# A change to a kernel

A Trainium2 kernel in raw Bass. Each change is traced through the code before it is run; then its result is given, and at the end why.

## The inputs

From the reference program:

~~~python
kernel_name = 'mk_flamingo_gated_d2_seqx_r4_9b6004'
~~~

The reference program's inputs, by name, type and shape:

~~~text
x: float32 [8, 256, 512]
ctx_2048: float32 [8, 256, 512]
g_xattn: float32 [2]
g_ffn: float32 [2]
L0_xattn_q_w: float32 [512, 512]
L0_xattn_q_b: float32 [512]
L0_xattn_k_w: float32 [512, 512]
L0_xattn_k_b: float32 [512]
L0_xattn_v_w: float32 [512, 512]
L0_xattn_v_b: float32 [512]
L0_xattn_k_img_w: float32 [512, 512]
L0_xattn_k_img_b: float32 [512]
L0_xattn_v_img_w: float32 [512, 512]
L0_xattn_v_img_b: float32 [512]
L0_xattn_o_w: float32 [512, 512]
L0_xattn_o_b: float32 [512]
L0_xattn_norm_q_w: float32 [512]
L0_xattn_norm_k_w: float32 [512]
L0_xattn_norm_k_img_w: float32 [512]
L0_ffn_w_gate: float32 [2048, 512]
L0_ffn_w_up: float32 [2048, 512]
L0_ffn_w_down: float32 [512, 2048]
L0_ffn_ln_weight: float32 [2048]
L1_xattn_Wq: float32 [512, 2048]
L1_xattn_Wk: float32 [512, 2048]
L1_xattn_Wv: float32 [512, 2048]
L1_xattn_Wo: float32 [2048, 512]
L1_ffn_ln1_w: float32 [512]
L1_ffn_ln2_w: float32 [512]
L1_ffn_kv_d_w: float32 [512, 128]
L1_ffn_q_d_w: float32 [512, 128]
L1_ffn_k_u_w: float32 [128, 256]
L1_ffn_v_u_w: float32 [128, 512]
L1_ffn_q_u_w: float32 [128, 256]
L1_ffn_rope_k_w: float32 [512, 256]
L1_ffn_rope_q_w: float32 [128, 256]
L1_ffn_o_w: float32 [512, 512]
L1_ffn_sh_gate: float32 [512, 256]
L1_ffn_sh_up: float32 [512, 256]
L1_ffn_sh_down: float32 [256, 512]
L1_ffn_r_gate: float32 [7, 512, 256]
L1_ffn_r_up: float32 [7, 512, 256]
L1_ffn_r_down: float32 [7, 256, 512]
L1_ffn_router_w: float32 [512, 7]
L1_ffn_router_b: float32 [7]
~~~

## The kernel

This version passes the check below. Parts that the changes do not touch are left out, as marked.

~~~python
from contextlib import ExitStack
import numpy as np
import concourse.bass as bass
from concourse import mybir
F32 = mybir.dt.float32
F32R = mybir.dt.float32r
BF16 = mybir.dt.bfloat16
ALU = mybir.AluOpType
AF = mybir.ActivationFunctionType
AX = mybir.AxisListType
WORDS = 53208
# ... lines 12 to 18 stand in the diff
        self.sem, self.val, self.at, self.lag = sem, val, at, lag
def flat(marks):
# ... lines 21 to 25 left out
class Queue:
    def __init__(self, sem, lag=0.0):
        self.sem, self.n, self.seen, self.todo, self.clock, self.lag, self.table = sem, 0, {}, [], 0.0, lag, None
    def wait(self, *after):
        last = {}
        for m in flat(after):
            if id(m.sem) not in last or last[id(m.sem)].val < m.val:
                last[id(m.sem)] = m
        for m in last.values():
            if self.seen.get(id(m.sem), 0) < m.val:
# ... lines 36 to 40 left out
        self.table = op.table or self.table
# ... lines 42 to 57 left out
class Op:
    def __init__(self, queue, length, emits, after, slot=None, flight=None, quiet=False, table=None):
        self.quiet, self.table = quiet, table
        self.queue, self.length, self.emits, self.slot, self.flight = queue, length, emits, slot, flight
        self.after = list(flat(after))
        self.ready = max([m.at + m.lag for m in self.after], default=0.0)
    def start(self):
        load = 1300.0 if self.table and self.table != self.queue.table else 0.0
        return max(self.queue.clock, self.ready) + load
    def now(self):
        return self.queue.put(self)
class Slot:
    def __init__(self, sem):
        self.sem, self.n = sem, 0
class Plan:
    def __init__(self):
        self.later, self.jobs = [], []
    def add(self, due, job, held=True, early=0.0):
# ... lines 76 to 114 left out
    def __init__(self, core, start, end):
        self.core, self.free, self.waiting, self.asked = core, [(start, end, [])], [], 0
    def find(self, words, low, high):
        best = None
        for i, (start, end, marks) in enumerate(self.free):
# ... lines 120 to 132 left out
    def take(self, words, due, low=0, high=WORDS):
# ... lines 134 to 145 left out
        _, begin, marks = found[0]
        rest = []
# ... lines 148 to 152 left out
        self.free = rest
        return begin, marks
    def give(self, begin, words, marks):
        self.free = sorted([*self.free, (begin, begin + words, list(flat(marks)))], key=lambda f: f[0])
class Ring:
    def __init__(self, items=(), marks=(), uses=None, memory=None):
        self.free, self.turn, self.left, self.memory, self.places = [(i, list(marks)) for i in items], 0, uses, memory, {}
    def add(self, item, places, marks):
        self.places[id(item)] = places
        self.back(item, marks)
    def take(self, turn=None, readers=1):
# ... lines 164 to 167 left out
        self.free = [f for f in self.free if f is not best]
# ... lines 169 to 185 left out
    def __init__(self, ring, item, free, readers):
        self.ring, self.item, self.free, self.readers, self.ends = ring, item, free, readers, []
    def done(self, *marks):
        self.ends += marks
        self.readers -= 1
        assert self.readers >= 0
        if not self.readers:
            self.ring.back(self.item, self.ends)
class Core:
    def __init__(self, nc, stack):
# ... lines 196 to 201 left out
        self.bank = [stack.enter_context(nc.psum_tensor(f"bank{i}", [128, 512], F32)) for i in range(8)]
        self.base = (nc.sbuf_base + 31) // 32 * 32
        stack.enter_context(nc.sbuf_tensor("memory", [128, WORDS], F32))
# ... lines 205 to 217 left out
    def new(self, shape, dt=F32):
        at = self.top
        self.top += self.words(shape, dt)
        assert self.top <= FIXED, self.top
        return self.tile(shape, dt, at)
    def ring(self, plan, due, uses, count, *specs, slots=0, step=0.0, within=(0, WORDS)):
        ring = Ring(uses=uses, memory=self.memory)
        for i in range(count):
            plan.add(due + i * step, self.grow(ring, due + i * step, specs, slots, within), held=False)
        return ring
    def grow(self, ring, due, specs, slots, within):
        item, places, free = [], [], []
# ... lines 230 to 239 left out
    def fixed(self, count, *specs):
        items = [tuple(self.new(*s) for s in specs) for _ in range(count)]
        return Ring([i[0] if len(i) == 1 else i for i in items])
    def sem(self, name):
        return self.stack.enter_context(self.nc.semaphore(name))
    def slots(self, n):
        self.names += n
        return [Slot(self.sem(f"dma{self.names - i}")) for i in range(n)]
    def engines_done(self):
        return [q.last() for q in (self.pe, self.act, self.dve, self.pool)]
    def arrival(self, start, n):
        self.bus = max(self.bus, start) + n / 360.0
        return self.bus + 910.0
    def load(self, slot, out, in_, *after):
        n = 4 * out.free_size() * out.partition_size()
        return Op(self.sp, 475.0, [lambda e: e.dma_start(out, in_)], after, slot, lambda now: self.arrival(now + 650.0, n))
    store = load
    def copy(self, out, in_, *after, scale=1.0, func=AF.Copy, bias=None, accum=None):
        more = {k: v for k, v in (("bias", bias), ("accum_out", accum)) if v is not None}
        return Op(self.act, 45.0 + 0.86 * out.free_size() + (95.0 if accum is not None else 0.0) + (100.0 if bias is not None else 0.0)
                  + (0.0 if isinstance(scale, float) else 85.0),
                  [lambda e: e.activation(out, in_, func, scale=scale, **more)], after, table=func if func in TABLES else None)
    def move(self, pairs, *after):
        act = [lambda e, o=o, i=i: e.activation(o, i, AF.Copy) for o, i in pairs]
        dve = [lambda e, o=o, i=i: e.tensor_copy(o, i) for o, i in pairs]
        return (Op(self.act, sum(45.0 + 0.86 * o.free_size() for o, _ in pairs), act, after),
                Op(self.dve, sum(70.0 + 1.05 * o.free_size() for o, _ in pairs), dve, after))
    def both(self, out, a, b, op, *after):
        return Op(self.dve, 70.0 + 1.05 * out.free_size(), [lambda e: e.tensor_tensor(out, a, b, op)], after)
    def join(self, out, a, b, op, *after):
        return self.both(out, a, b, op, *after), self.pool_both(out, a, b, op, *after)
    def scalars(self, out, a, s0, s1, op0, op1, *after, fast=False):
        more = () if op1 is None else (op1,)
        return Op(self.dve, 70.0 + (0.55 if fast else 1.1) * out.free_size() + 52.0 * sum(not isinstance(s, (float, type(None))) for s in (s0, s1)),
                  [lambda e: e.tensor_scalar(out, a, s0, s1, op0, *more)], after)
    def fused(self, out, a, s, b, op0, op1, *after):
        return Op(self.dve, 90.0 + 1.1 * out.free_size(),
                  [lambda e: e.scalar_tensor_tensor(out, a, s, b, op0, op1)], after)
    def reduce(self, out, in_, op, *after, **more):
        return Op(self.dve, 70.0 + 1.05 * in_.free_size(), [lambda e: e.tensor_reduce(out, in_, AX.X, op, **more)], after)
# ... lines 280 to 286 left out
    def op(self, queue, length, emit, *after):
        return Op(queue, length, [emit], after)
    def turns(self, pairs, ident, *after):
        emits = [lambda e, o=o, i=i: e.transpose(o, i, ident) for o, i in pairs]
        cols = sum(i.free_size() for _, i in pairs)
        return Op(self.pe, 0.86 * cols if ident.dtype == F32 else 5.0 * len(pairs) + 0.42 * sum(o.free_size() for o, _ in pairs), emits, after)
    def products(self, parts, *after):
        emits = [lambda e, p=p: e.matmul(p[0], p[1], p[2], start=p[3], stop=p[4]) for p in parts]
        return Op(self.pe, sum(0.5 * p[2].free_size() if p[1].dtype == F32 else 2.5 + 0.417 * max(p[2].free_size(), 192) for p in parts), emits, after)
def f32(ap):
    return ap.bitcast(F32)
def mm3(core, out, pairs, his, los, free, first=True, last=True, piece=4):
    hh = [[out, lh, rh, False, False] for lh, ll, rh, rl in pairs]
    rest = [[out, l, r, False, False] for lh, ll, rh, rl in pairs for l, r in ((lh, rl), (ll, rh))]
# ... lines 301 to 307 left out
def split(core, hi, lo, src, *after, near=False):
# ... lines 309 to 312 left out
    rest = core.join if near else core.both
    l = yield rest(lo, src, f32(hi), ALU.subtract, h, *after)
    return h, l
def split_in(core, hi, lo, src, load, piece, free):
    m = yield load
    his, los = [], []
    for i in range(0, hi.free_size(), piece):
        c = slice(i, min(i + piece, hi.free_size()))
        h, l = yield from split(core, hi[:, c], lo[:, c], src[:, c], m, free, near=True)
# ... lines 322 to 327 stand in the diff
    def __init__(self, core, A):
# ... lines 329 to 335 stand in the diff
        self.idb = core.new([128, 128], BF16)
        self.banks = Ring(range(8))
        graw = core.new([128, 4])
# ... lines 339 to 341 left out
        self.mhalf_ready = core.op(dve, 70.0, lambda e: e.memset(self.mhalf, -0.5)).now()
        zero = core.op(dve, 100.0, lambda e: e.memset(self.ident, 1.0)).now()
        one = core.op(pool, 300.0, lambda e: e.affine_select(
# ... lines 345 to 351 stand in the diff
        self.st, self.mv, self.ve, self.rs = t[:, 0:6], t[:, 6:8], t[:, 8:9], t[:, 9:10]
def layernorm(core, C, S, x, y, x_ready, free, eps=1e-5):
# ... lines 354 to 358 left out
    m = yield core.scalars(y, x, s.mv[:, 0:1], s.rs, ALU.subtract, ALU.mult, r, free, fast=True)
# ... lines 360 to 376 stand in the diff
        self.sums, self.sum_ready, self.rb_ready = {}, {}, {}
        self.d_loan, self.d_ready, self.s_ready, self.v_ready, self.o_ready, self.pt_ready = {}, {}, {}, {}, {}, {}
    def parts(self, b, n, t, x, done):
        core = self.core
# ... lines 381 to 395 left out
        core = self.core
        half = pair // 4
        slot = yield from self.s.take(8 * b + pair, 2)
        marks = []
# ... lines 400 to 423 left out
        core, C, n = self.core, self.C, 16 * b + h
# ... lines 425 to 432 left out
        slot, ready = self.s_ready[b, h // 2]
        bank = yield from self.banks.take()
        B = core.bank[bank.item]
# ... lines 436 to 459 left out
        pt = yield from self.pt.take(n)
        bank = yield from self.banks.take()
        B = core.bank[bank.item]
# ... lines 463 to 470 left out
        core, C = self.core, self.C
# ... lines 472 to 474 left out
        pts = [self.pt_ready[n + j] for j in range(4)]
        bank = yield from self.banks.take()
        B = core.bank[bank.item]
# ... lines 478 to 488 left out
        rb, rb_ready = self.rb_ready[4 * b + g]
# ... lines 490 to 492 left out
        bs = yield from self.bs.take(4 * b + g)
# ... lines 494 to 510 left out
        rb = yield from self.rb.take(g)
# ... lines 512 to 515 left out
def phase_a(core, C, A, plan, at, x_in, x_out, x_ready):
    pe, act, dve, pool = core.pe, core.act, core.dve, core.pool
    banks = C.banks
    def ring(when, uses, count, *specs, slots=0):
        return core.ring(plan, at(when), uses, count, *specs, slots=slots)
    W = {n: ring(-60 + i, 1, 1, ([128, 2048], F32R), ([128, 2048], F32R, F32), slots=1) for i, n in enumerate("qkvo")}
    raws = ring(-60, 16, 2, ([128, 512], F32), slots=1)
    xs = ring(-60, 16, 2, ([128, 512], F32), slots=1)
    ys = ring(-60, 34, 3, ([128, 512], F32))
# ... lines 525 to 528 left out
    H = Heads32(core, C, plan, at)
# ... lines 530 to 532 left out
    consts = core.slots(4)
    ready = {}
# ... lines 535 to 537 left out
        E0, (BIAS, SEL) = y1.item, bias.item
        rows = []
        for i, n in enumerate(("q_b", "q_b", "k_b", "k_b")):
            rows.append((yield core.load(consts[i], E0[32 * i:32 * i + 1, :], A[n], y1.free)))
        zero = []
# ... lines 543 to 547 left out
        his = []
        for r in (0, 32, 64, 96):
            his.append((yield core.copy(BIAS[r:r + 1, :], E0[r:r + 1, :], rows, zero)))
        los = []
# ... lines 552 to 569 left out
        hi, lo, raw, slot = w.item
        load = core.load(slot, raw, A["w" + n].rearrange("p k n -> p (k n)"), w.free)
        his, los = yield from split_in(core, hi, lo, raw, load, 512, w.free)
# ... lines 573 to 575 left out
        X, slot = x.item
# ... lines 577 to 580 left out
        bank = yield from banks.take()
        B = core.bank[bank.item]
# ... lines 583 to 591 left out
        r, slot = raw.item
# ... lines 593 to 596 left out
    def project(b, n, t):
        src = ("ln" if n == "q" else "ctx", b, t)
# ... lines 599 to 602 left out
        bank = yield from banks.take()
        B = core.bank[bank.item]
# ... lines 605 to 608 left out
        if n != "v":
            yield lambda: "bias" in ready
            bias, marks = ready["bias"]
            BIAS, SEL = bias.item
# ... lines 613 to 617 left out
        bank, m = yield from project(b, n, t)
        ps = core.bank[bank.item][:, :]
# ... lines 620 to 637 left out
        bank, m = yield from project(b, "v", t)
# ... lines 639 to 641 left out
        X, slot, _ = x.item
# ... lines 643 to 655 left out
        bank = yield from banks.take()
        B = core.bank[bank.item]
# ... lines 658 to 663 left out
        X, _, slot = x.item
# ... lines 665 to 690 left out
    def __init__(self, core, C, A, plan, due, step):
        self.core, self.C = core, C
        self.T = core.nc.dram_tensor("ternary", (3, 128, 16, 512), BF16, kind="Internal").ap()
        self.raws = core.ring(plan, due, 99, 2, ([128, 512], F32), slots=1)
        self.outs = core.ring(plan, due, 48, 2, ([128, 512], BF16), slots=1)
        self.stored, self.factor, self.sums, self.scale = {}, {}, {i: [] for i in range(3)}, {}
        src = [A[n].rearrange("p a b -> p (a b)").rearrange("p (j n) -> p j n", n=512) for n in ("w_gate", "w_up", "w_down")]
        for n in range(96):
            i, j = n // 16 % 3, n % 16
            plan.add(due + n * step, (self.magnitude if n < 48 else self.convert)(src[i], i, j), held=False)
        for i in range(3):
            plan.add(due + (16 * i + 16) * step, self.mean(i), held=False)
    def magnitude(self, src, i, j):
        core, C = self.core, self.C
        raw = yield from self.raws.take()
        r, slot = raw.item
# ... lines 707 to 711 left out
        core, C = self.core, self.C
# ... lines 713 to 717 left out
        bank = yield from C.banks.take()
        B = core.bank[bank.item]
# ... lines 720 to 723 left out
        self.scale[i] = yield core.op(core.dve, 70.0, lambda e: e.reciprocal(C.scale[:, i:i + 1], C.mean[:, i:i + 1]), w)
        self.factor[i] = yield core.scalars(C.mean[:, i:i + 1], C.mean[:, i:i + 1], 1.0 / 127, None, ALU.mult, None, self.scale[i])
    def convert(self, src, i, j):
        core, C = self.core, self.C
# ... lines 728 to 730 left out
        r, slot = raw.item
        t, st = out.item
# ... lines 733 to 742 left out
    banks = C.banks
    def ring(when, uses, count, *specs, slots=0, step=0.0):
        return core.ring(plan, at(when), uses, count, *specs, slots=slots, step=at(step) - at(0.0))
    T = {(i, j): ring(-3.0 + 0.01 * i, 1, 1, ([128, 4, 512], BF16)) for i in range(3) for j in range(4)}
    xs = ring(-4.0, 16, 16, ([128, 512], F32), slots=1, step=0.25)
    ys = ring(-4.0, 16, 2, ([128, 512], F32))
    yb = ring(-3.9, 16, 2, ([128, 512], BF16))
    xq = ring(-3.9, 16, 2, ([128, 512], BF16))
    sg = ring(-2.0, 64, 3, ([128, 512], F32))
# ... lines 752 to 754 left out
    hb = ring(-0.9, 16, 2, ([128, 2048], BF16), step=0.1)
    hq = ring(-0.8, 16, 2, ([128, 2048], BF16), step=0.1)
    small = core.fixed(4, ([128, 16], F32))
    stats = Ring([Stats(core) for _ in range(2)])
    ld_w, ld_t = core.slots(1), core.slots(12)
    ready = {}
# ... lines 761 to 771 left out
        bank = yield from banks.take()
        B = core.bank[bank.item][:, :].bitcast(BF16)[:, 0:128 * n]
# ... lines 774 to 780 left out
        X, slot = x.item
        m = yield core.load(slot, X, x_in[t * 128:(t + 1) * 128, :], x.free, x_ready[t])
        st = yield from stats.take(t)
        Y = yield from ys.take(t)
        sm = yield from small.take(t, 1)
        S, y, fr = sm.item, Y.item, sm.free
# ... lines 787 to 806 left out
        S, h = sm.item, ready["h", t]
# ... lines 808 to 830 left out
        u, S, fr, hl = ready["u", t], sm.item, sm.free, ready["h", t]
# ... lines 832 to 891 left out
def phase_c(core, C, A, plan, at, x_kept, x_out, x_ready):
    SCALE = float(128) ** -0.5
    banks = C.banks
    def ring(when, uses, count, *specs, slots=0, step=0.0):
        return core.ring(plan, at(when), uses, count, *specs, slots=slots, step=at(step) - at(0.0))
# ... lines 897 to 899 left out
    HALVES = [([128, 512], F32R), ([128, 512], F32R, F32)] * 4
# ... lines 901 to 1055 left out
    def project(i, t):
# ... lines 1057 to 1067 left out
        x, xm = x_kept[2 * b + t]
# ... lines 1069 to 1093 left out
def phase_d(core, C, A, plan, at, x_in, x_ready, h_out, out, h_ready, out_ready, sh):
    act, dve, pool = core.act, core.dve, core.pool
    banks = C.banks
    SCALE = -float(32) ** -0.5
    def ring(when, uses, count, *specs, slots=0, within=(PLACE_E, WORDS - SIZE_E)):
        return core.ring(plan, at(when), uses, count, *specs, slots=slots, within=within)
    def pairs(when, uses, count, shape, **more):
# ... lines 1101 to 1114 stand in the diff
    fs = ring(-20, 32, 3, ([128, 16, 32], F32), **soon)
    ras = ring(-20, 32, 2, ([128, 16, 16], F32), ([128, 16, 16], F32), **soon)
    MASK = core.new([128, 256])
# ... lines 1118 to 1126 stand in the diff
    ROT = core.new([128, 2, 2, 16])
# ... lines 1128 to 1134 stand in the diff
        m = yield core.load(consts[0], l1.item, A["ln1"].partition_broadcast(128), l1.free)
        ready["l1"] = l1, m
        ready["rot"] = yield core.load(consts[1], ROT, A["rot"])
        m = yield core.load(consts[3], RWR, A["router_w"].rearrange("p k n -> p (k n)"))
        ready["rw"] = yield from split(core, *RW, RWR, m)
        ready["rb"] = yield core.load(consts[4], RB, A["router_b"].partition_broadcast(128))
    def late():
# ... lines 1142 to 1149 stand in the diff
        m = yield core.load(consts[2], l2.item, A["ln2"].partition_broadcast(128), l2.free)
        ready["l2"] = l2, m
    def weights(n):
        w = yield from W[n].take(None, 8 if n in ("kvd", "qd") else 16)
        both, raw, slot = w.item
        load = core.load(slot, raw[:, 1], A[{"gu": "sh_gu", "dn": "sh_d"}.get(n, n)].rearrange("p k n -> p (k n)"), w.free)
        his, los = yield from split_in(core, both[:, 0], both[:, 1], raw[:, 1], load, 512, w.free)
# ... lines 1157 to 1159 left out
    def times(out, n, lhs, marks, free, swap=False):
        yield lambda: ("w", n) in ready
        w, wh, wl = ready["w", n]
        his, los = marks
# ... lines 1164 to 1264 left out
    def finish(b, t):
        rows = slice(b * 256 + t * 128, b * 256 + (t + 1) * 128)
        yield lambda: all((b, g) in H.o_ready for g in range(4)) and ("w", "ow") in ready and "l2" in ready
        x = yield from xrs.take(2 * b + t)
        X, slot, st = x.item
        xm = yield core.load(slot, X, x_in[rows, :], x.free, x_ready[2 * b + t])
# ... lines 1271 to 1282 left out
        d = yield core.fused(X, Y.item, C.gate[:, 3:4], X, ALU.mult, ALU.add, h, xm, C.gate_ready)
        Z, slot = z.item
        l2, lm = ready["l2"]
# ... lines 1286 to 1292 stand in the diff
        else:
            sx = yield core.store(st, out[rows, :], X, d)
# ... lines 1295 to 1314 left out
    def shared(b, t):
        rows = slice(b * 256 + t * 128, b * 256 + (t + 1) * 128)
        yield lambda: ("ht", b, t) in ready
        (ht, h, l), (x, xm) = ready["ht", b, t], ready["x", b, t]
        bank = yield from banks.take()
        B = core.bank[bank.item]
        m = yield from times(B[:, :], "gu", [[p[:, k * 128:(k + 1) * 128] for p in ht.item] for k in range(4)], (h, l), bank.free)
# ... lines 1322 to 1329 stand in the diff
        B = core.bank[bank.item]
        m = yield core.turns([(B[:, k * 128:(k + 1) * 128], S[:, k * 128:(k + 1) * 128]) for k in range(2)], C.ident, g, bank.free)
        sg.done(m)
        h, l = yield from split(core, *hs.item, B[:, 0:256], m, hs.free)
        bank.done(l)
        bank = yield from banks.take()
        B = core.bank[bank.item]
# ... lines 1337 to 1343 stand in the diff
        out_ready[2 * b + t] = s
    plan.add(at(-29), constants())
    plan.add(at(5), late())
    for b in range(8):
# ... lines 1348 to 1361 left out
        for g in range(4):
            plan.add(at(w + 4 * g + 3.4), H.invert(4 * b + g))
            plan.add(at(w + 4 * g + 3.5), H.group(b, g))
# ... lines 1365 to 1370 stand in the diff
    I32, U32 = mybir.dt.int32, mybir.dt.uint32
    banks = C.banks
    def ring(when, uses, count, *specs, slots=0):
        return core.ring(plan, at(when), uses, count, *specs, slots=slots, within=(0, PLACE_E))
    def pairs(when, uses, count, shape):
# ... lines 1376 to 1397 stand in the diff
        _, free = yield from core.memory.take(SIZE_E, due, at, at + SIZE_E)
        his, los = [], []
        for i, (src, o, n) in enumerate(((A["r_gu"][x], 0, 2048), (A["r_d"][x], 4096, 1024))):
            raw, o = core.tile([128, n], F32, at + o + n), x * SIZE_E + o
            load = core.load(ld_w[2 * x + i], raw, src.rearrange("p k n -> p (k n)"), free)
# ... lines 1403 to 1406 left out
    def products(out, lhs, at, off, n, first, last, *after):
        def rhs(o):
            if at:
                return WE[:, bass.ds(at["at"] + o, 512)]
            w = sh["gu" if o < 4096 else "dn"][0].item[0].rearrange("p i n -> p (i n)")
            return w[:, o % 4096:o % 4096 + 512]
# ... lines 1413 to 1419 stand in the diff
        if tile is not None:
            yield Op(core.pe, 250.0, [lambda e: where.update(at=e.value_load(EXP[0:1, tile:tile + 1], min_val=0, max_val=6 * SIZE_E))],
# ... lines 1422 to 1428 stand in the diff
        hb = yield from hs.take()
        bank = yield from banks.take()
        B = core.bank[bank.item]
        lh, ll = ([p[:, k * 128:(k + 1) * 128] for k in range(4)] for p in xt.item)
        yield products(B[:, :], lh, where, 0, 4, True, False, h, his, bank.free)
# ... lines 1434 to 1441 stand in the diff
        bank = yield from banks.take()
        B = core.bank[bank.item]
# ... lines 1444 to 1454 left out
        return bank, m
    def shared(T):
# ... lines 1457 to 1470 stand in the diff
        out_ready[T] = s
    def routed(s):
# ... lines 1473 to 1486 stand in the diff
        a = yield Op(pool, 1040.0, [lambda e: e.indirect_dma_start(
            out, bass.IndirectOffsetOnAxis(ids, 0), o.item[0], None, compute_op=ALU.add)], [y, before], added, lambda now: core.arrival(now + 1300.0, 2 ** 18))
        o.done(a)
# ... lines 1490 to 1499 stand in the diff
        one = yield core.op(pool, 100.0, lambda e: e.memset(LOW, 1.0))
        low = yield core.op(pool, 200.0, lambda e: e.affine_select(
# ... lines 1502 to 1504 left out
        u = yield core.op(pool, 200.0, lambda e: e.affine_select(
            U, U, [[1, 128]], ALU.is_gt, 0.0, base=0, channel_multiplier=-1), u1)
        nth = []
# ... lines 1508 to 1537 stand in the diff
            for s in shape:
                n *= s
            at_.append(at_[-1] + n)
# ... lines 1541 to 1547 stand in the diff
        pj, pe = bcast(PR, 2, [128, 2, 7, 7]), bcast(PR, 3, [128, 2, 7, 7])
        g = yield core.both(GT, pj, pe, ALU.is_gt, p, free)
# ... lines 1550 to 1564 left out
        q = yield core.both(Q, SEL, bcast(V.rearrange("p t x -> p (t x)"), 1, [128, 2, 14]), ALU.mult, v, sel, free)
        vi = yield core.reduce(VI, Q.rearrange("p i (t x) -> p (i t) x", t=2), ALU.add, q, free)
# ... lines 1567 to 1602 stand in the diff
        f = yield core.scalars(FL, FL, MAGIC, None, ALU.subtract, None, f)
# ... lines 1604 to 1619 stand in the diff
    plan.add(at(-6.0), tiles(), held=False, early=300.0)
    for x in range(7):
# ... lines 1622 to 1626 left out
def build(nc, A, out):
    with ExitStack() as root:
        core = Core(nc, root)
        C = Common(core, A)
        def dram(name, shape):
            return nc.dram_tensor(name, shape, F32, kind="Internal").ap()
# ... lines 1633 to 1639 stand in the diff
        phase_b(core, C, A, plan, when(350.0, 13.0), x1, r1, ternary, k2)
        phase_c(core, C, A, plan, when(565.0, 7.2), k2, x3, r3)
# ... lines 1642 to 1661 left out
def rows(w):
    return np.ascontiguousarray(w.reshape(-1, 128, w.shape[1]).transpose(1, 0, 2))
def rotation():
# ... lines 1665 to 1667 left out
    both = np.stack([np.concatenate([cos, cos], 1), np.concatenate([-sin, sin], 1)], 1)
# ... lines 1669 to 1703 left out
def kernel(**inputs):
# ... lines 1705 to 1708 left out
    for name, a in arrange(inputs).items():
        arrays[f"in_{name}_dram"] = a
        A[name] = nc.dram_tensor(f"in_{name}_dram", a.shape, mybir.dt.from_np(a.dtype), kind="ExternalInput").ap()
# ... lines 1712 to 1715 left out
~~~

## The check

Each version is built for the chip and then run in the instruction-level simulator with its race detector on. The run must end, and the outputs must be finite and agree with the reference within bounds. A version can fail by a data race, a semaphore race, a deadlock, NaN or inf, wrong values, a read of memory that it has not written, or a refusal by the build. The simulator fills memory that was never written with NaN and refuses most reads of bytes that still belong to an earlier tile. The race detector takes semaphore waits and drains, with what follows from them, as order. Queue order serves between TensorE's matmuls and transposes, except in the row-tile case below; on another engine it does not order a compute instruction's write after an earlier compute instruction's read, whatever the distance. It also counts as data races, when nothing orders them, two engines on one PSUM bank and 32-partition quadrant, reads included; two matmuls from different row tiles of one tiling mode into one bank and quadrant; and two Pool instructions in which different Q7 cores both read or both write the same 16 partitions, the cores being counted from each operand's start partition. A wait on an engine's compute instruction covers its earlier compute instructions. Most reads of SBUF or PSUM bytes last written under another tensor's name are refused, padding included.

## Change 1, to the kernel above

~~~diff
--- before.py
+++ after.py
@@ -12,7 +12,7 @@
 FIXED = 2008
 SIZE_E = 6144
 PLACE_E = WORDS - 7 * SIZE_E
-TABLES = AF.Exp, AF.Silu, AF.Sigmoid, AF.Tanh
+TABLES = AF.Exp, AF.Silu
 MAGIC = 1.5 * 2.0 ** 23
 class Mark:
     def __init__(self, sem, val, at, lag=0.0):
@@ -322,6 +322,10 @@
         his.append(h)
         los.append(l)
     return his, los
+def swiglu(core, tmp, out, bank, m, *free):
+    t = yield core.copy(tmp, bank[:, 0:256], m, *free, func=AF.Tanh, scale=0.5)
+    t = yield core.fused(tmp, tmp, 1.0, bank[:, 0:256], ALU.add, ALU.mult, t)
+    return (yield core.both(out, tmp, bank[:, 256:512], ALU.mult, t, *free))
 def bcast(ap, axis, shape):
     return ap.unsqueeze(axis).to_broadcast(shape)
 class Common:
@@ -329,7 +333,7 @@
         dve, act, pool = core.dve, core.act, core.pool
         self.ident = core.new([128, 128])
         self.identr = core.new([128, 128], F32R)
-        self.gate, self.gate8 = core.new([128, 4]), core.new([128, 1])
+        self.gate, self.gate16 = core.new([128, 4]), core.new([128, 1])
         self.mhalf = core.new([128, 4])
         self.sums, self.mean, self.scale = core.new([128, 3, 17]), core.new([128, 3]), core.new([128, 3])
         self.lg, self.lg_ready = core.new([128, 16, 8]), {}
@@ -345,7 +349,7 @@
             self.ident, self.ident, [[-1, 128]], ALU.is_equal, 0.0, base=0, channel_multiplier=1), zero).now()
         self.ident_ready = [one, core.copy(self.identr, self.ident, one).now(), core.copy(self.idb, self.ident, one).now()]
         self.gate_ready = core.copy(self.gate, graw, m1, m2, func=AF.Tanh).now()
-        self.gate8_ready = core.scalars(self.gate8, self.gate[:, 3:4], 0.125, None, ALU.mult, None, self.gate_ready).now()
+        self.gate16_ready = core.scalars(self.gate16, self.gate[:, 3:4], 0.0625, None, ALU.mult, None, self.gate_ready).now()
 class Stats:
     def __init__(self, core):
         t = core.new([128, 10])
@@ -360,17 +364,17 @@
     S.done(m)
     return m
 class Heads32:
-    def __init__(self, core, C, plan, at, causal=None, within=(0, WORDS), small=(0, WORDS), soon=(0, WORDS)):
+    def __init__(self, core, C, plan, at, causal=None, within=(0, WORDS), soon=(0, WORDS), pts=6):
         self.core, self.C, self.banks, self.causal = core, C, C.banks, causal
         def ring(when, uses, count, *specs, within=within):
             return core.ring(plan, at(when), uses, count, *specs, within=within)
         self.d = {(n, half): ring(-14 + half, 8, 1, ([128, 2, 8, 3, 32], F32R), within=soon) for half in range(2) for n in "qk"}
         self.s = ring(-5, 64, 3, ([96, 512], F32R), ([96, 512], F32R), within=soon)
         self.e = ring(-2, 128, 3, ([128, 512], F32), within=soon)
-        self.pt = ring(-1.9, 128, 6, ([128, 512], F32))
+        self.pt = ring(-1.9, 128, pts, ([128, 512], F32))
         self.v = ring(-1.8, 8, 2, ([128, 2, 512], F32))
-        self.bs = ring(-1.7, 32, 1, ([128, 256], F32), within=small)
-        self.rb = ring(-1.7, 32, 1, ([128, 2, 4, 32], F32), within=small)
+        self.bs = ring(-1.7, 32, 1, ([128, 256], F32))
+        self.rb = ring(-1.7, 32, 1, ([128, 2, 4, 32], F32))
         self.o = {g: ring(-1.6, 8, 1, ([128, 256], F32R), ([128, 256], F32R)) for g in range(4)}
         self.nm = core.fixed(4, ([128, 2], F32))
         self.sm = core.fixed(3, ([128, 2, 4], F32), ([128, 2, 4], F32))
@@ -1101,14 +1105,18 @@
         return ring(when, uses, count, (shape, F32R), (shape, F32R), **more)
     SIZE = {"kvd": (4, 128), "qd": (4, 128), "ku": (1, 256), "qu": (1, 512), "rk": (4, 256), "vu": (1, 512), "ow": (4, 512), "gu": (4, 512), "dn": (2, 512)}
     LAST = WORDS - SIZE_E
-    place = {"ow": (PLACE_E, LAST), "gu": (LAST, LAST + 4096), "dn": (LAST + 4096, WORDS)}
+    place, at_ = {"ow": (PLACE_E, LAST), "gu": (LAST, LAST + 4096), "dn": (LAST + 4096, WORDS)}, FIXED
+    for n, (k, c) in SIZE.items():
+        if n not in place:
+            place[n] = at_, at_ + 2 * k * c
+            at_ += 2 * k * c
     low, soon = {"within": (0, PLACE_E)}, {"within": (PLACE_E, WORDS - SIZE_E)}
     xs = ring(-30, 16, 2, ([128, 512], F32), slots=1, **soon)
     l1s = ring(-30, 1, 1, ([128, 512], F32), **soon)
-    ys = ring(-30, 16, 6, ([128, 512], F32))
+    ys = ring(-30, 16, 5, ([128, 512], F32))
     zs = ring(-30, 33, 2, ([128, 512], F32), slots=1)
     W = {n: ring(12 if n in ("gu", "dn") else -29 + i, 1, 1, ([128, 2, k * c], F32R, F32), slots=1,
-                 within=place.get(n, low["within"]))
+                 within=place[n])
          for i, (n, (k, c)) in enumerate(SIZE.items())}
     lns = pairs(-28, 8, 1, [128, 2, 4, 128], **soon)
     lats = pairs(-26, 8, 1, [128, 2, 256], **soon)
@@ -1118,9 +1126,9 @@
     zero = core.op(pool, 100.0, lambda e: e.memset(MASK, 0.0)).now()
     mask = core.op(pool, 300.0, lambda e: e.affine_select(
         MASK, MASK, [[-1, 256]], ALU.is_ge, 2.0 ** 126, base=128, channel_multiplier=1), zero).now()
-    H = Heads32(core, C, plan, at, within=(PLACE_E, WORDS - SIZE_E), small=(0, PLACE_E), soon=soon["within"], causal=(MASK, mask))
+    H = Heads32(core, C, plan, at, within=(PLACE_E, WORDS - SIZE_E), soon=soon["within"], causal=(MASK, mask), pts=5)
     xrs = ring(5, 16, 2, ([128, 512], F32), slots=2)
-    l2s = ring(5, 1, 1, ([128, 512], F32), **low)
+    l2s = ring(5, 1, 1, ([128, 512], F32))
     hts = pairs(8, 16, 2, [128, 512])
     sgs = ring(9, SOON, 1, ([128, 256], F32), **low)
     hss = pairs(9, SOON, 1, [128, 256])
@@ -1128,7 +1136,7 @@
     stats = Ring([Stats(core) for _ in range(2)])
     sums = core.fixed(4, ([128, 3], F32))
     RWR, RW, RB = core.new([128, 32]), (core.new([128, 32], F32R), core.new([128, 32], F32R)), core.new([128, 7])
-    consts = core.slots(7)
+    consts = core.slots(8)
     ready = {}
     def constants():
         l1 = yield from l1s.take(None, 16)
@@ -1142,8 +1150,8 @@
         z = yield from zs.take()
         m = yield core.op(dve, 350.0, lambda e: e.memset(z.item[0], 0.0), z.free)
         s = []
-        for i, t in enumerate((h_out, out)):
-            s.append((yield core.store(consts[5 + i], t[2048:2176, :], z.item[0], m)))
+        for i, (to, n) in enumerate(((h_out[2048:2176, 0:512], 512), (out[2048:2176, :], 512), (h_out[2048:2176, 512:520], 8))):
+            s.append((yield core.store(consts[5 + i], to, z.item[0][:, 0:n], m)))
         z.done(*s)
         h_ready["rest"] = s
         l2 = yield from l2s.take(None, 16)
@@ -1286,7 +1294,7 @@
         m = yield from rms(Z, Y.item, l2.item, lm, h, z.free)
         l2.done(m)
         Y.done(m, d)
-        s = yield core.store(slot, h_out[rows, :], Z, m)
+        s = yield core.store(slot, h_out[rows, 0:512], Z, m)
         h_ready[2 * b + t] = s
         if 2 * b + t < SOON:
             ready["x", b, t] = x, d
@@ -1322,8 +1330,7 @@
         ht.done(m)
         sg = yield from sgs.take()
         S = sg.item
-        s = yield core.copy(S, B[:, 0:256], m, sg.free, func=AF.Silu)
-        g = yield core.both(S, B[:, 256:512], S, ALU.mult, s)
+        g = yield from swiglu(core, S, S, B, m, sg.free)
         bank.done(g)
         hs = yield from hss.take()
         bank = yield from banks.take()
@@ -1337,7 +1344,7 @@
         m = yield from times(B[:, :], "dn", [[p[:, k * 128:(k + 1) * 128] for p in hs.item] for k in range(2)], (h, l), bank.free)
         hs.done(m)
         X, _, st = x.item
-        d = yield core.fused(X, B[:, :], C.gate8, X, ALU.mult, ALU.add, m, xm, C.gate8_ready)
+        d = yield core.fused(X, B[:, :], C.gate16, X, ALU.mult, ALU.add, m, xm, C.gate16_ready)
         bank.done(d)
         s = yield core.store(st, out[rows, :], X, d)
         x.done(s)
@@ -1365,6 +1372,7 @@
     for i, n in enumerate(SIZE):
         plan.add(at({"gu": -5.0, "dn": -4.0}.get(n, -30.0 + i)), weights(n))
 SOON = 4
+COLS = 7 * 16
 TILES = 38
 def phase_e(core, C, A, plan, at, h_in, out, h_ready, out_ready, sh, done):
     act, dve, pool = core.act, core.dve, core.pool
@@ -1376,22 +1384,29 @@
         return ring(when, uses, count, (shape, F32R), (shape, F32R))
     N = 16 - SOON + TILES
     WE = core.tile([128, 7 * SIZE_E], F32R, PLACE_E)
-    xs = ring(-18, N, 3, ([128, 512], F32), slots=3)
+    xs = ring(-18, N, 3, ([128, 520], F32), slots=2)
     xts = pairs(-18, N, 2, [128, 512])
     sgs = ring(-18, N, 2, ([128, 256], F32))
     hs = ring(-18, N, 2, ([128, 256], F32))
     hts = pairs(-18, N, 2, [128, 256])
     outs = ring(-18, N, 3, ([128, 512], F32), slots=2)
-    scratch = ring(-50, 10, 1, ([128, 392], F32), ([128, 16], BF16))
-    pays = core.fixed(2, ([128, 8], F32), ([128, 4], F32))
-    IDS, TAB = core.new([128, TILES]).bitcast(I32), core.new([128, TILES, 2])
+    scratch = ring(-50, 10, 1, ([128, 320], F32), ([128, 16], BF16))
+    picks = ring(-49.9, 16, 1, ([128, 2, 128], F32R), ([128, 2, COLS], F32R))
+    cols = ring(-49.8, 1, 1, ([128, 128], F32))
+    last = ring(-18.5, 1, 1, ([COLS, 128], F32), ([128, TILES], F32))
+    experts = ring(-18.5, TILES, 1, ([128, TILES, 7], F32))
+    scores = core.fixed(2, ([128, 2, 8], F32))
+    weigh = core.fixed(3, ([128, 8], F32))
+    IDS = core.new([128, TILES]).bitcast(I32)
     EXP = core.new([1, TILES]).bitcast(I32)
+    TAB = core.new([128, COLS])
     LOW, NTH = core.new([128, 7, 7]), core.new([128, 2, 14])
     ONE, U = core.new([128, 128], BF16), core.new([128, 128], BF16)
-    OFF, BASE, SF, ROW = core.new([128, 7]), core.new([128, 7]), core.new([128, TILES]), core.new([128, TILES])
-    table = core.nc.dram_tensor("places", (8 * 2048, 2), F32, kind="Internal").ap()
-    ld_w = core.slots(15)
-    scat, added = core.slots(4), core.slots(1)[0]
+    OFF, BASE, SF = core.new([128, 7]), core.new([128, 7]), core.new([128, TILES])
+    ROW, FREE, TOK = core.new([128, 1]), core.new([128, 1]), core.new([128, 16])
+    ld_w = core.slots(14)
+    st_w = core.slots(2)
+    added = core.slots(1)[0]
     ready = {"w": {}}
     def weights(x, due):
         at = PLACE_E + x * SIZE_E
@@ -1413,7 +1428,7 @@
         emits = [lambda e, k=k: e.matmul(out, lhs[k], rhs(off + k * 512), start=first and k == 0, stop=last and k == n - 1)
                  for k in range(n)]
         return Op(core.pe, 216.0 * n, emits, after)
-    def expert(X, m, tile, his, los):
+    def expert(X, m, k, tile, his, los):
         xt = yield from xts.take()
         bank = yield from banks.take()
         B, where = core.bank[bank.item], {}
@@ -1422,7 +1437,7 @@
                      [ready["exp"]], quiet=True)
         m = yield core.turns([(B[:, k * 128:(k + 1) * 128], X.item[0][:, k * 128:(k + 1) * 128]) for k in range(4)], C.ident,
                              m, bank.free, C.ident_ready)
-        X.done(m)
+        X.done(m, k)
         h, l = yield from split(core, *xt.item, B[:, :], m, xt.free)
         bank.done(l)
         sg = yield from sgs.take()
@@ -1434,8 +1449,7 @@
         yield products(B[:, :], ll, where, 0, 4, False, False, l)
         m = yield products(B[:, :], lh, where, 2048, 4, False, True, los)
         xt.done(m)
-        s = yield core.copy(sg.item, B[:, 0:256], m, sg.free, func=AF.Silu)
-        g = yield core.both(hb.item, B[:, 256:512], sg.item, ALU.mult, s, hb.free)
+        g = yield from swiglu(core, sg.item, hb.item, B, m, sg.free, hb.free)
         bank.done(g)
         sg.done(g)
         ht = yield from hts.take()
@@ -1457,14 +1471,14 @@
         rows = slice(T * 128, (T + 1) * 128)
         yield lambda: len(sh) == 2 and T in h_ready
         X = yield from xs.take()
-        m = yield core.load(X.item[3], X.item[0], h_in[rows, :], X.free, h_ready[T])
-        bank, m = yield from expert(X, m, None, *([*sh["gu"][i], *sh["dn"][i]] for i in (1, 2)))
+        m = yield core.load(X.item[2], X.item[0][:, 0:512], h_in[rows, 0:512], X.free, h_ready[T])
+        bank, m = yield from expert(X, m, None, None, *([*sh["gu"][i], *sh["dn"][i]] for i in (1, 2)))
         for w in sh.values():
             w[0].done(m)
         o = yield from outs.take()
         x, ld, st = o.item
         r = yield core.load(ld, x, out[rows, :], o.free, h_ready[T])
-        d = yield core.fused(x, core.bank[bank.item][:, :], C.gate8, x, ALU.mult, ALU.add, m, r, C.gate8_ready)
+        d = yield core.fused(x, core.bank[bank.item][:, :], C.gate16, x, ALU.mult, ALU.add, m, r, C.gate16_ready)
         bank.done(d)
         s = yield core.store(st, out[rows, :], x, d)
         o.done(s)
@@ -1473,14 +1487,21 @@
         mine = range(6 if s < 16 else 7)
         yield lambda: "rows" in ready and "exp" in ready and all(x in ready["w"] for x in mine)
         X = yield from xs.take()
-        m = yield gather(X.item[2], TAB[:, s, :], table, IDS[:, s:s + 1], 2 ** 10, X.free, ready["rows"], ready["routed", 7])
-        ids = TAB[:, s, 0:1].bitcast(U32)
-        m = yield gather(X.item[1], X.item[0], h_in, ids, 2 ** 18, m, X.free, [h_ready[T] for T in (*range(16), "rest")])
+        ids = IDS[:, s:s + 1].bitcast(U32)
+        m = yield Op(pool, 1040.0, [lambda e: e.indirect_dma_start(X.item[0], None, h_in, bass.IndirectOffsetOnAxis(ids, 0))],
+                     [X.free, ready["rows"], [h_ready[T] for T in (*range(16), "rest")], ready["weights"]], X.item[1],
+                     lambda now: core.arrival(now + 1300.0, 2 ** 18))
+        wt = yield from weigh.take()
+        W, x, E = wt.item, X.item[0], ready["experts"]
+        k = yield core.op(dve, 150.0, lambda e: e.tensor_tensor_reduce(
+            W[:, 0:7], x[:, 512:519], E.item[:, s, :], 1.0, 0.0, ALU.mult, ALU.add, W[:, 7:8]), m, wt.free, ready["rows"])
+        E.done(k)
         w = [ready["w"][x] for x in mine]
-        bank, m = yield from expert(X, m, s, [v[0] for v in w], [v[1] for v in w])
+        bank, m = yield from expert(X, m, k, s, [v[0] for v in w], [v[1] for v in w])
         o = yield from outs.take()
-        y = yield core.copy(o.item[0], core.bank[bank.item][:, :], m, o.free, scale=TAB[:, s, 1:2])
+        y = yield core.copy(o.item[0], core.bank[bank.item][:, :], m, k, o.free, scale=W[:, 7:8])
         bank.done(y)
+        wt.done(y)
         yield lambda: s == 0 or ("add", s - 1) in ready
         yield lambda: all(T in out_ready for T in range(16))
         before = [ready["add", s - 1]] if s else [[out_ready[T] for T in range(16)], h_ready["rest"]]
@@ -1490,10 +1511,6 @@
         ready["add", s] = a
         if s == TILES - 1:
             done.append(a)
-    def gather(slot, to, src, rows, size, *after):
-        rows = rows.bitcast(U32)
-        return Op(pool, 1040.0, [lambda e: e.indirect_dma_start(to, None, src, bass.IndirectOffsetOnAxis(rows, 0))], after, slot,
-                  lambda now: core.arrival(now + 1300.0, size))
     def do(emit, *after, n=14):
         return core.op(dve, 70.0 + 1.05 * n, emit, *after)
     def constants():
@@ -1508,30 +1525,27 @@
         for i in range(2):
             nth.append((yield do(lambda e, i=i: e.memset(NTH[:, i, :], float(i)))))
         r = yield from scratch.take()
-        R = r.item[0]
-        marks = []
-        for tile, times, n, by in ((OFF, 2.0 ** 18, 7, 0), (SF, 1.0, TILES, 0), (ROW, 1.0, TILES, 16)):
-            t = R[:, 0:tile.free_size()]
-            marks.append((yield core.op(pool, 200.0, lambda e, t=t, n=n, by=by: e.iota(
-                t.bitcast(I32), [[1, n]], base=0, channel_multiplier=by), marks, r.free)))
+        ready["col"] = yield from cols.take()
+        R, COL = r.item[0], ready["col"].item
+        marks = [ready["col"].free]
+        for tile, times, n, base, by in ((OFF, 2048.0, 7, 0, 0), (SF, 1.0, TILES, 0, 0), (COL, 1.0, 128, 0, 0), (ROW, 1.0, 1, 0, 1),
+                                         (FREE, 1.0, 1, 2048, 1), (TOK, 1.0, 16, -2048, 1)):
+            t = R[:, 0:n]
+            marks.append((yield core.op(pool, 200.0, lambda e, t=t, n=n, base=base, by=by: e.iota(
+                t.bitcast(I32), [[128 if n == 16 else 1, n]], base=base, channel_multiplier=by), marks, r.free)))
             marks.append((yield do(lambda e, t=t, tile=tile, times=times: e.tensor_scalar(
                 tile, t.bitcast(I32), times, None, ALU.mult), marks, n=n)))
-        E = R[:, 0:256].rearrange("p (a c) -> p a c", c=2)
-        i1 = yield core.op(pool, 300.0, lambda e: e.iota(
-            E[:, :, 0].bitcast(I32), [[0, 128]], base=2048, channel_multiplier=1), marks)
-        i2 = yield core.op(pool, 300.0, lambda e: e.memset(E[:, :, 1], 0.0), marks)
-        z = yield core.store(ld_w[14], table.rearrange("(x p s) c -> p x (s c)", x=8, p=128),
-                             R[:, 0:256].rearrange("p (x a) -> p x a", x=8), i1, i2)
-        r.done(z)
+        r.done(*marks)
+        zero = yield do(lambda e: e.memset(TAB, 0.0), n=COLS)
         base = yield do(lambda e: e.tensor_copy(BASE, OFF), marks)
         ready["const"] = [low, ones, u, nth, marks, base]
-        ready["off"], ready["places"] = marks, [z]
+        ready["off"], ready["tab"], ready["weights"] = marks, zero, []
     def route(b):
         yield lambda: all(T in C.lg_ready for T in (2 * b, 2 * b + 1))
         yield lambda: "const" in ready and (not b or ("off", b - 1) in ready)
         r = yield from scratch.take()
         R, S01 = r.item[0], r.item[1][:, 0:14]
-        free, const = r.free, ready["const"]
+        free, const, COL = r.free, ready["const"], ready["col"].item
         at_ = [0]
         def tmp(*shape):
             n = 1
@@ -1541,7 +1555,7 @@
             t, d = R[:, at_[-2]:at_[-1]], "abc"[:len(shape)]
             return t.rearrange(f"p ({' '.join(d)}) -> p {' '.join(d)}", **dict(zip(d, shape))) if len(d) > 1 else t
         GT, EQ, PR, RANK, V = tmp(2, 7, 7), tmp(2, 7, 7), tmp(2, 7), tmp(14), tmp(2, 7)
-        SEL, Q, VI, F, W2, SUM = tmp(2, 14), tmp(2, 14), tmp(4), tmp(4), tmp(2, 2), tmp(2)
+        SEL, Q, VI, F, PL, VAL, SUM = tmp(2, 14), tmp(2, 14), tmp(4), tmp(4), tmp(2, 2), tmp(2, 2), tmp(2)
         p = yield core.copy(PR, C.lg[:, 2 * b:2 * b + 2, 0:7], [C.lg_ready[T] for T in (2 * b, 2 * b + 1)], free, func=AF.Exp, scale=-1.0)
         p = yield core.scalars(PR, PR, 1.0, None, ALU.add, None, p)
         p = yield do(lambda e: e.reciprocal(PR, PR), p, n=28)
@@ -1567,36 +1581,51 @@
         f = yield core.scalars(F, VI, 1.0 / 128, -0.5 + 1.0 / 256, ALU.mult, ALU.add, vi, free)
         f = yield core.scalars(F, F, MAGIC, None, ALU.add, None, f)
         f = yield core.scalars(F, F, MAGIC, None, ALU.subtract, None, f)
-        w = yield core.fused(VI, F, -128.0, VI, ALU.mult, ALU.add, f)
-        w = yield core.fused(VI, VI, 16.0, F, ALU.mult, ALU.add, w)
-        a = yield from pays.take()
-        PAY, ADR = a.item[0].rearrange("p (i t c) -> p i t c", i=2, t=2), a.item[1].bitcast(I32)
-        adr = yield do(lambda e: e.tensor_copy(ADR, VI), w, a.free)
-        ids = yield core.op(pool, 150.0, lambda e: e.iota(
-            PAY[:, :, :, 0].bitcast(I32), [[0, 2], [128, 2]], base=256 * b, channel_multiplier=1), a.free)
-        q = yield core.both(Q, SEL, bcast(PR.rearrange("p t x -> p (t x)"), 1, [128, 2, 14]), ALU.mult, vi, p)
-        w = yield core.reduce(W2, Q.rearrange("p i (t x) -> p i t x", t=2), ALU.add, q, free)
-        t = yield core.both(SUM, W2[:, 0, :], W2[:, 1, :], ALU.add, w, free)
-        t = yield do(lambda e: e.reciprocal(SUM, SUM), t)
-        t = yield core.scalars(SUM, SUM, C.gate8, None, ALU.mult, None, t, C.gate8_ready)
-        w = yield core.both(PAY[:, :, :, 1], W2, bcast(SUM, 1, [128, 2, 2]), ALU.mult, t, a.free)
-        r.done(w, adr)
-        marks = []
-        for j in range(4):
-            i, t = divmod(j, 2)
-            slot = scat[j]
-            marks.append((yield Op(pool, 1040.0, [lambda e, i=i, t=t: e.indirect_dma_start(
-                table, bass.IndirectOffsetOnAxis(ADR[:, 2 * i + t:2 * i + t + 1].bitcast(U32), 0), PAY[:, i, t, :], None)],
-                [adr, w, ids, ready["places"]], slot, lambda now: now + 1700.0)))
-        a.done(*marks)
-        ready["places"] = marks
-        ready["routed", b] = marks
+        w = yield core.fused(PL.rearrange("p i t -> p (i t)"), F, -128.0, VI, ALU.mult, ALU.add, f)
+        v = yield core.both(VAL, bcast(TOK[:, 2 * b:2 * b + 2], 1, [128, 2, 2]), PL, ALU.subtract, w, const)
+        bank = yield from banks.take()
+        B = core.bank[bank.item]
+        for i in range(2):
+            pick = yield from picks.take(2 * b + i)
+            L, P = pick.item
+            o = yield core.both(L, bcast(COL, 1, [128, 2, 128]), bcast(PL[:, i, :], 2, [128, 2, 128]), ALU.is_equal, w, const, pick.free)
+            ps = []
+            for t in range(2):
+                ps.append((yield core.scalars(P[:, t, :], COL[:, 0:COLS], F[:, 2 * i + t:2 * i + t + 1], VAL[:, i, t:t + 1],
+                                              ALU.is_equal, ALU.mult, f, v, const, pick.free)))
+            m = yield core.products([(B[:, 0:COLS], L[:, t, :], P[:, t, :], i == t == 0, i == t == 1) for t in range(2)], o, ps, bank.free)
+            pick.done(m)
+        ready["tab"] = yield core.both(TAB, TAB, B[:, 0:COLS], ALU.add, m, ready["tab"])
+        bank.done(ready["tab"])
+        ready["routed", b] = True
+        sc = yield from scores.take()
+        W = sc.item[:, :, 0:7]
+        z = yield core.op(pool, 80.0, lambda e: e.memset(sc.item, 0.0), sc.free)
+        x = yield core.fused(W, RANK.rearrange("p (t x) -> p t x", t=2), 2.0, PR, ALU.is_lt, ALU.mult, k, z)
+        y = yield core.reduce(SUM, W, ALU.add, x, free)
+        y = yield do(lambda e: e.reciprocal(SUM, SUM), y)
+        x = yield core.fused(W, W, C.gate16, bcast(SUM, 2, [128, 2, 7]), ALU.mult, ALU.mult, y, C.gate16_ready)
+        r.done(x, ready["tab"])
+        st = []
+        for t in range(2):
+            rows = slice(256 * b + 128 * t, 256 * b + 128 * t + 128)
+            st.append((yield core.store(st_w[t], h_in[rows, 512:520], sc.item[:, t, :], x)))
+        sc.done(*st)
+        ready["weights"] = ready["weights"] + st
     def tiles():
         yield lambda: all(("routed", b) in ready for b in range(8))
         r = yield from scratch.take()
-        R, free = r.item[0], r.free
-        N, FL, TE, X49, S = R[:, 0:7], R[:, 8:15], R[:, 16:23], R[:, 24:73].rearrange("p (a b) -> p a b", a=7), R[:, 24:24 + TILES]
-        GE, EF = R[:, 80:80 + 7 * TILES].rearrange("p (s x) -> p s x", x=7), R[:, 348:348 + TILES]
+        R, free, COL = r.item[0], r.free, ready["col"].item
+        N, FL, TE, X49, S = R[:, 0:7], R[:, 8:15], R[:, 16:23], R[:, 24:73].rearrange("p (a b) -> p a b", a=7), R[:, 80:80 + TILES]
+        EF = R[:, 120:120 + TILES]
+        es = yield from experts.take(None, TILES)
+        GE = es.item
+        la = yield from last.take()
+        TABT, OH = la.item
+        bank = yield from banks.take()
+        B = core.bank[bank.item]
+        m = yield core.turns([(B[0:COLS, 0:128], TAB)], C.ident, ready["tab"], bank.free, C.ident_ready)
+        tt = yield core.move([(TABT, B[0:COLS, 0:128])], m, la.free)
         n = yield core.both(N, OFF, BASE, ALU.subtract, ready["off"], free)
         f = yield core.scalars(FL, N, 1.0 / 128, 127.0 / 128 - 0.5 + 1.0 / 256, ALU.mult, ALU.add, n, free)
         f = yield core.scalars(FL, FL, MAGIC, None, ALU.add, None, f)
@@ -1604,16 +1633,23 @@
         x = yield core.both(X49, bcast(FL, 1, [128, 7, 7]), LOW, ALU.mult, f, free)
         t = yield core.reduce(TE, X49, ALU.add, x, free)
         t = yield core.both(TE, TE, FL, ALU.add, t)
-        g = yield core.both(GE, bcast(SF, 2, [128, TILES, 7]), bcast(TE, 1, [128, TILES, 7]), ALU.is_ge, t, free)
+        g = yield core.both(GE, bcast(SF, 2, [128, TILES, 7]), bcast(TE, 1, [128, TILES, 7]), ALU.is_ge, t, es.free)
         x = yield core.reduce(EF, GE, ALU.add, g, free)
         g = yield core.both(GE, GE, bcast(FL, 1, [128, TILES, 7]), ALU.mult, x)
         g = yield core.reduce(S, GE, ALU.add, g)
-        g = yield core.fused(S, EF, 2048.0, S, ALU.mult, ALU.subtract, g)
-        g = yield core.both(S, S, ROW, ALU.add, g)
-        ready["rows"] = yield do(lambda e: e.tensor_copy(IDS, S), g, n=38)
-        x = yield core.scalars(EF, EF, 6.0, float(SIZE_E), ALU.min, ALU.mult, g)
+        g = yield core.fused(S, EF, 16.0, S, ALU.mult, ALU.subtract, g)
+        g = yield core.both(S, S, SF, ALU.add, g)
+        o = yield core.scalars(OH, S, ROW, None, ALU.is_equal, None, g, la.free)
+        m = yield core.products([(B[:, 128:128 + TILES], TABT, OH[0:COLS, :], True, True)], o, tt)
+        la.done(m)
+        i = yield core.scalars(IDS, B[:, 128:128 + TILES], FREE, None, ALU.add, None, m)
+        bank.done(i)
+        e = yield core.both(GE, bcast(EF, 2, [128, TILES, 7]), bcast(COL[:, 0:7], 1, [128, TILES, 7]), ALU.is_equal, g)
+        ready["col"].done(e)
+        x = yield core.scalars(EF, EF, 6.0, float(SIZE_E), ALU.min, ALU.mult, e)
         ready["exp"] = yield do(lambda e: e.tensor_copy(EXP, EF[0:1, :]), x, n=38)
-        r.done(ready["exp"], ready["rows"])
+        r.done(ready["exp"], i)
+        ready["experts"], ready["rows"] = es, [i, e]
     plan.add(at(-49.0), constants(), held=False)
     for b in range(8):
         plan.add(at(-47.0 + 5.0 * b), route(b), held=False, early=300.0 if b == 7 else 0.0)
@@ -1633,7 +1669,7 @@
         def when(start, unit):
             return lambda u: start + unit * u
         plan = Plan()
-        x1, x3, h4 = dram("x1", (2048, 512)), dram("x3", (2048, 512)), dram("h4", (2176, 512))
+        x1, x3, h4 = dram("x1", (2048, 512)), dram("x3", (2048, 512)), dram("h4", (2176, 520))
         r1, k2, r3, r4, r5, sh, done = {}, {}, {}, {}, {}, {}, []
         phase_a(core, C, A, plan, when(0.0, 2.7), A["x"], x1, r1)
         ternary = Ternary(core, C, A, plan, 40.0, 2.7)
~~~

### Trace

1. Hunks in order.
- `TABLES` drops Sigmoid and Tanh.
- `swiglu` is new: Tanh on ACT, then two DVE operations.
- `gate8` becomes `gate16`, factor 0.0625.
- `Heads32` gets `pts` and loses `small`.
- Phase d gives every weight ring a fixed place, takes `ys` down to 5 and `consts` up to 8, and makes `h_out` 520 columns wide.
- Phase e drops the DRAM `places` table. It gains `TAB` [128,112], `picks`, `cols`, `last`, `experts`, `scores`, `weigh` and `st_w` (2 slots).
- `expert` takes `k`, and `routed` gathers once.
- `route` builds one-hot products and stores router weights to `h_in[rows, 512:520]`.
- `tiles` transposes `TAB` and selects columns. `h4` becomes (2176, 520).

2. `swiglu`: is the factor right? tanh(x/2)+1 equals 2·sigmoid(x), so the result is twice silu(x)·up. 0.125 becomes 0.0625 in the shared and routed paths alike. ACT reads the bank after `m`, and DVE reads it after `t`, so no two engines meet on the bank. Each DVE instruction has one PSUM input. `TABLES` feeds only `load` in `start`, which is timing.

3. Places: `kvd` 1024, `qd` 1024, `ku` 512, `qu` 1024, `rk` 2048 and `vu` 1024 words run from 2008 to 8664, disjoint and below `PLACE_E` = 53208 − 43008 = 10200. The allocator's body is left out, so a total over time cannot be formed. Fixed storage, counted in elements before any rounding: `pays` −24, `TAB` +36, `scores` +32, `weigh` +24, `ROW`/`FREE`/`TOK` −20, about +48 words. The full sum against 2008 is not printed.

4. Scratch of 320 words: GT 98, EQ 98, PR 14, RANK 14, V 14, SEL 28, Q 28, VI 4, F 4, PL 4, VAL 4, SUM 2 make 312. In `tiles`, `EF` ends at 158. Uses are 1 + 8 + 1 = 10, as declared.

5. Constants: `OFF` is 2048x, so `VI` divided by 128 gives column 16x + tile, at most 111, inside `COLS` = 112. `TOK` is token − 2048, `FREE` is 2048 + p and `ROW` is p. Each iota writes `R[:, 0:n]` after the preceding `marks`, which include the DVE read of the same scratch. This closes.

6. `route` values: `PL` is the place inside the tile, and `VAL` = token − 2048 − PL. It is never below −2175, a 12-bit integer. Does F32R keep it? The Trainium skill does not give the width of F32R; the three-product scheme of hi and lo parts is consistent with 12 bits, but nothing printed proves it. The product puts `VAL` at `TAB[PL, F]`. `FREE` later adds 2048 + p with p = PL and returns the token. An empty place gives 2048 + p, a zero row.

7. Accumulation: `i == t == 0` is true only for the first product and `i == t == 1` only for the last, all four into `B[:, 0:112]`. One group, one `first_mm`, as the Trainium skill's PSUM page requires. `picks` has one buffer, so i = 1 waits for the matmuls of i = 0. `TAB` is added after `m` and the earlier `ready["tab"]`; `r.done(x, ready["tab"])` keeps the next route off the scratch.

8. `tiles`: the transpose writes `B[0:112, 0:128]`, `tt` copies it, and the product into `B[:, 128:166]` waits for `o` and `tt`. S = 16e + (s − start). For an unused tile e = 7, so S ≥ 112, `OH[0:112]` is zero and `IDS` = 2048 + p. `e` rewrites `GE` after the last reduce and `EF` is clamped after `e`. `experts` has 38 readers and `E.done(k)` runs 38 times.

9. `routed`: the gather waits for the rows and `ready["weights"]`. `k` reads `x[:, 512:519]` after the gather, and `X.done(m, k)` keeps the buffer until it is finished. In `shared(T)`, `k` is None; whether `flat` drops None stands in lines left out. `ready["routed", b]` is set before the weight stores are appended, but `tiles` still needs the scratch released after `x` and a long chain, so an early read of the list seems unlikely.

10. DRAM columns: phase d stores `h_out[rows, 0:512]`, route stores 512:520, and the filler rows get both parts under `consts[5]` to `consts[7]`. The bytes are disjoint. `sc.item` column 7 is written by the Pool memset that `x` follows through `z`.

11. Semaphores of the weight stores. The lines are `scores = core.fixed(2, ...)`, `st_w = core.slots(2)`, `sc = yield from scores.take()`, `z = ... memset(sc.item, 0.0), sc.free`, and `core.store(st_w[t], h_in[rows, 512:520], sc.item[:, t, :], x)`. Slot index is t, not the buffer.
- Trip b = 0: first buffer, `st_w[0]` goes to 16 and `st_w[1]` to 16.
- Trip b = 1: the other buffer has empty `free`, and its stores wait only for `x`, targets 32 and 32.
- Trip b = 2: the first buffer again; `z` on Pool waits for `st_w` ≥ 16, and the stores aim at 48.

12. Does anything make store 1 wait for store 0? The only mark given is `x`, whose chain includes DVE work, `gate16_ready`, a memset of the other buffer, and ACT's Exp with the `C.lg_ready` marks before it. Both stores go through the SP queue, but the Trainium skill's DMA page says completion is not FIFO per issuing engine, and that two DMAs in flight sharing one semaphore let a wait for the earlier pass on the later one's increments. So the wait for 16 in trip 2 can be met by increments of store 1. The removed scatter listed `ready["places"]`, the previous marks, on each reuse of `scat[j]`; that wait has gone and nothing printed takes its place.

13. Could `Queue.put` itself wait for the slot's previous value? Its body is left out. Other printed slots go with one buffer (`xs`, `outs`, `raws`), are used once (phase d's `consts`, `ld_w`) or are chained explicitly (`added`), which fits a `put` that adds no such wait. The last trip is sound, since the gather waits for 128 on each slot, the sum of all eight stores. The buffer-reuse waits at b = 2 to 7 are the exposed ones.

14. Weighing: arithmetic, shapes and PSUM order close on the printed lines. The None mark, F32R width and space rest on unseen matter. The shared `st_w[t]` across two `scores` buffers is likely exposed unless an unseen line orders it. The forecast is a semaphore race at those waits, with a real chance that hidden slot handling closes it.

Verdict before the run: it fails with a semaphore race (chance of passing: 42 in 100).

### Result

The version passed the check.

## Why change 1 passed

A near version produced NaN or inf:

~~~text
NonfiniteError: h4 has 128 nan elements, 0.19230769230769232% of the runs that the gather moves
~~~

From that version to this one:

~~~diff
--- before.py
+++ after.py
@@ -1601,5 +1601,6 @@
         sc = yield from scores.take()
         W = sc.item[:, :, 0:7]
-        x = yield core.fused(W, RANK.rearrange("p (t x) -> p t x", t=2), 2.0, PR, ALU.is_lt, ALU.mult, k, sc.free)
+        z = yield core.op(pool, 80.0, lambda e: e.memset(sc.item, 0.0), sc.free)
+        x = yield core.fused(W, RANK.rearrange("p (t x) -> p t x", t=2), 2.0, PR, ALU.is_lt, ALU.mult, k, z)
         y = yield core.reduce(SUM, W, ALU.add, x, free)
         y = yield do(lambda e: e.reciprocal(SUM, SUM), y)
@@ -1609,5 +1610,5 @@
         for t in range(2):
             rows = slice(256 * b + 128 * t, 256 * b + 128 * t + 128)
-            st.append((yield core.store(st_w[t], h_in[rows, 512:519], W[:, t, :], x)))
+            st.append((yield core.store(st_w[t], h_in[rows, 512:520], sc.item[:, t, :], x)))
         sc.done(*st)
         ready["weights"] = ready["weights"] + st
~~~

The place where the near version broke is the eighth router column. `h4` became `(2176, 520)`, and `routed` gathers whole rows into `X.item[0]`, 520 wide. Columns 0 to 511 come from phase d, so for token rows only `route` can write 512 to 519.

The near version stored `W[:, t, :]`, seven columns, to `512:519`, so column 519 stayed unwritten. One missing element in 520 is 0.1923 %, and 128 gathered rows give 128: exactly the message.

The passing version stores `sc.item[:, t, :]` to `512:520`. Element 7 of that tile is outside `W`, so `memset(sc.item, 0.0)` supplies it, and `x` waits for `z`, ordering the memset before the store. Filler rows get both parts from the loop in `late`. The gather lists `h_ready` and `ready["weights"]`.

The rule comes from the task's check and the message: memory never written holds NaN, and the gather's runs must be finite, although `k` reads only `512:519`, so no arithmetic uses column 519.

The forecast race on `st_w` did not occur in the run. Printed lines show no wait between the trip 0 and trip 1 stores; whether an unseen line orders them is not shown. The skill's warning about two DMAs sharing one semaphore remains valid in general.

On a chip. No chip run of this version is shown, and a pass in the simulator leaves that open.

The trace in hindsight. The forecast of a race, built in steps 12 to 14, went wrong. Step 12 correctly found that `core.store(st_w[t], h_in[rows, 512:520], sc.item[:, t, :], x)` names no earlier store. It then concluded that the wait for 16 can be met by store 1, which holds only if nothing orders the two stores. Step 13 left that open but leaned that way, from how other slots happen to be used. Those uses also fit a `put` that does wait, and `Slot` carries its own count `n`. Step 14 kept the proviso "unless an unseen line orders it", yet its forecast still rested on that leaning. The passing version has the same shared slots, and the run reported no race.

Step 10 reached the right place but checked only writers. It did not set the gather's 520-column read beside the seven columns of `W`. The width of `sc.item`, `W = sc.item[:, :, 0:7]` and the store to `512:520` showed before the run that column 519 depends on the memset.

Step 9 left the order of `ready["weights"]` at "seems unlikely". That was not a closing line: the scratch release after `x` that it names comes before the stores are appended and does not order the append.

To carry over. When a change widens a DRAM row that a gather fetches whole, list the writer of every column, padding included, and trace each stored SBUF element to its own write. Do not make the use patterns of other semaphores stand for the behaviour of a queue function.
